# ELU subtraction of the attention layer moved wholly to GpSimd, with its per-half semaphores merged into one counter

A Trainium2 kernel in raw Bass, reviewed for correctness before it was run.

## The reference

~~~python
import numpy as np
import jax
import jax.numpy as jnp
def _softmax(x, axis=-1):
    return jax.nn.softmax(x, axis=axis)
def _gelu(x):
    return jax.nn.gelu(x, approximate=True)
def _silu(x):
    return jax.nn.silu(x)
def _sigmoid(x):
    return jax.nn.sigmoid(x)
def _layernorm(x, axis=-1, eps=1e-5):
    m = jnp.mean(x, axis=axis, keepdims=True)
    v = jnp.var(x, axis=axis, keepdims=True)
    return (x - m) / jnp.sqrt(v + eps)
def _scatter_add(tgt, idx, src, axis=0):
    return tgt.at[idx].add(src)
def _segment_sum(src, seg, n):
    return jax.ops.segment_sum(src, seg, n)
kernel_name = 'mk_adj_preln_d4_adj_512_fc15c1'
def setup_inputs(seed: int = 0):
    np.random.seed(seed)
    _w = jnp.asarray
    def _rec_inputs():
        import jax
        import jax.numpy as jnp
        _gk = jax.random.key(seed)
        x = 7.22e-05 + 1 * jax.random.normal(jax.random.fold_in(_gk, 1), (64, 256, 512), jnp.float32)
        _a = jax.random.bernoulli(jax.random.fold_in(_gk, 2), 0.125, (64, 256, 256))
        _a = jnp.logical_or(_a, jnp.swapaxes(_a, -1, -2))
        _a = jnp.logical_or(_a, jnp.eye(256, dtype=bool))
        _af = _a.astype(jnp.float32)
        _af = _af * jax.random.uniform(jax.random.fold_in(_gk, 3), (64, 256, 256), jnp.float32, 0.05, 1)
        adj = _af
        return x, adj
    x, adj = _rec_inputs()
    def _L0_gnn_setup():
        import jax, jax.numpy as jnp
        import numpy as np
        IN_F = 512
        OUT_F = 512
        ALPHA = 0.2
        NEG_INF = -9000000000000000.0
        key = jax.random.key(seed)
        k1, k2, k3, k4 = jax.random.split(key, 4)
        B, S = (8, 2048)
        hidden_state = jax.random.normal(k1, (B, S, IN_F), dtype=jnp.float32)
        adjacent_matrix = jax.random.uniform(k2, (B, S, S), dtype=jnp.float32)
        bound = 1.0 / np.sqrt(IN_F)
        W = jax.random.uniform(k3, (IN_F, OUT_F), dtype=jnp.float32, minval=-bound, maxval=bound)
        a_bound = 1.414 * np.sqrt(6.0 / (2 * OUT_F + 1))
        a = jax.random.uniform(k4, (2 * OUT_F, 1), dtype=jnp.float32, minval=-a_bound, maxval=a_bound)
        return {'hidden_state': hidden_state, 'adjacent_matrix': adjacent_matrix, 'W': W, 'a': a}
    _L0_gnn_all = _L0_gnn_setup()
    _L0_gnn_in = {k: v for k, v in _L0_gnn_all.items() if k in ('W', 'a', )}
    del _L0_gnn_all
    def _L1_gnn_setup():
        import jax, jax.numpy as jnp
        import numpy as np
        N = 8192
        F = 512
        C = 512
        key = jax.random.key(seed)
        k1, k2, k3 = jax.random.split(key, 3)
        X = jax.random.normal(k1, (1, N, F), dtype=jnp.float32)
        A = jax.random.uniform(k2, (1, N, N), dtype=jnp.float32)
        kernel = jax.random.normal(k3, (F, C), dtype=jnp.float32) * (1.0 / np.sqrt(F))
        bias = jnp.zeros((C,), dtype=jnp.float32)
        return {'X': X, 'A': A, 'kernel': kernel, 'bias': bias}
    _L1_gnn_all = _L1_gnn_setup()
    _L1_gnn_in = {k: v for k, v in _L1_gnn_all.items() if k in ('kernel', 'bias', )}
    del _L1_gnn_all
    def _L2_gnn_setup():
        import jax, jax.numpy as jnp
        import numpy as np
        key = jax.random.key(seed)
        k1, k2, k3 = jax.random.split(key, 3)
        B, N, F, D = (8, 2048, 512, 512)
        x = jax.random.normal(k1, (B, N, F), dtype=jnp.float32)
        a = jax.random.uniform(k2, (B, N, N), dtype=jnp.float32)
        kernel = jax.random.normal(k3, (F, D), dtype=jnp.float32) * (1.0 / np.sqrt(F))
        return {'x': x, 'a': a, 'kernel': kernel}
    _L2_gnn_all = _L2_gnn_setup()
    _L2_gnn_in = {k: v for k, v in _L2_gnn_all.items() if k in ('kernel', )}
    del _L2_gnn_all
    def _L3_gnn_setup():
        import jax, jax.numpy as jnp
        import numpy as np
        EPS = 1e-06
        key = jax.random.key(seed)
        k1, k2, k3 = jax.random.split(key, 3)
        B, N, F, O = (8, 4096, 512, 512)
        x = jax.random.normal(k1, (B, N, F), dtype=jnp.float32)
        adj = jax.random.uniform(k2, (B, N, N), dtype=jnp.float32)
        W = jax.random.normal(k3, (O, 2 * F), dtype=jnp.float32) * (1.0 / np.sqrt(2 * F))
        return {'x': x, 'adj': adj, 'W': W}
    _L3_gnn_all = _L3_gnn_setup()
    _L3_gnn_in = {k: v for k, v in _L3_gnn_all.items() if k in ('W', )}
    del _L3_gnn_all
    return {
        "x": x,
        "adj": adj,
        "L0_gnn_W": _L0_gnn_in["W"],
        "L0_gnn_a": _L0_gnn_in["a"],
        "L1_gnn_kernel": _L1_gnn_in["kernel"],
        "L1_gnn_bias": _L1_gnn_in["bias"],
        "L2_gnn_kernel": _L2_gnn_in["kernel"],
        "L3_gnn_W": _L3_gnn_in["W"],
    }
def reference(x, adj, L0_gnn_W, L0_gnn_a, L1_gnn_kernel, L1_gnn_bias, L2_gnn_kernel, L3_gnn_W):
    import jax
    import jax.numpy as jnp
    def _L0_gnn_ref(hidden_state, adjacent_matrix, W, a):
        import jax, jax.numpy as jnp
        import numpy as np
        IN_F = 512
        OUT_F = 512
        ALPHA = 0.2
        NEG_INF = -9000000000000000.0
        Wh = jnp.einsum('bsi,io->bso', hidden_state, W)
        Wh1 = Wh @ a[:OUT_F, :]
        Wh2 = Wh @ a[OUT_F:, :]
        e = Wh1 + jnp.swapaxes(Wh2, 1, 2)
        e = jax.nn.leaky_relu(e, negative_slope=ALPHA)
        attention = jnp.where(adjacent_matrix > 0.5, e, NEG_INF)
        attention = jax.nn.softmax(attention, axis=1)
        h_prime = jnp.einsum('bst,bto->bso', attention, Wh)
        return jax.nn.elu(h_prime)
    def _L1_gnn_ref(X, A, kernel, bias):
        import jax, jax.numpy as jnp
        import numpy as np
        N = 8192
        F = 512
        C = 512
        Ah = A + jnp.eye(A.shape[-1], dtype=A.dtype)[None, :, :]
        dh = jax.lax.rsqrt(jnp.sum(Ah, axis=-1))
        An = dh[:, :, None] * Ah * dh[:, None, :]
        out = jnp.einsum('bnm,bmf,fc->bnc', An, X, kernel) + bias
        return jax.nn.relu(out)
    def _L2_gnn_ref(x, a, kernel):
        import jax, jax.numpy as jnp
        import numpy as np
        t = jnp.einsum('bnm,bmf->bnf', a, x)
        out = jnp.einsum('bnf,fd->bnd', t, kernel)
        out = jax.nn.relu(out)
        mask = (jnp.sum((x != 0).astype(jnp.float32), axis=-1, keepdims=True) > 0).astype(jnp.float32)
        return out * mask
    def _L3_gnn_ref(x, adj, W):
        import jax, jax.numpy as jnp
        import numpy as np
        EPS = 1e-06
        deg = jnp.sum(adj, axis=-1, keepdims=True)
        agg = jnp.einsum('bij,bjf->bif', adj, x) / jnp.maximum(deg, EPS)
        cat = jnp.concatenate([x, agg], axis=2)
        out = jnp.einsum('bnf,of->bno', cat, W)
        return jax.nn.relu(out)
    h = jnp.maximum(_layernorm(x, axis=-1), 0.0)
    x = x + _L0_gnn_ref(h, adj, L0_gnn_W, L0_gnn_a)
    h = jnp.maximum(_layernorm(x, axis=-1), 0.0)
    x = x + _L1_gnn_ref(h, adj, L1_gnn_kernel, L1_gnn_bias)
    h = jnp.maximum(_layernorm(x, axis=-1), 0.0)
    x = x + _L2_gnn_ref(h, adj, L2_gnn_kernel)
    h = jnp.maximum(_layernorm(x, axis=-1), 0.0)
    x = x + _L3_gnn_ref(h, adj, L3_gnn_W)
    return x
_drawn_inputs = setup_inputs
def setup_inputs(seed=0):
    import zlib
    import numpy as np
    out = dict(_drawn_inputs(seed))
    spreads = {'L1_gnn_bias': (0.0, 0.1)}
    factors = {'L0_gnn_a': 3.369}
    for name, (base, spread) in spreads.items():
        noise = np.random.default_rng([zlib.crc32(name.encode()), seed]).standard_normal(out[name].shape)
        drawn = base * np.exp(spread * noise) if base else spread * noise
        out[name] = jnp.asarray(drawn.astype(out[name].dtype))
    for name, factor in factors.items():
        out[name] = (out[name] * factor).astype(out[name].dtype)
    return out
~~~

## The kernel before

This version passed the check below.

Parts that the change does not touch are left out, as marked.

~~~python
from contextlib import ExitStack
import concourse.bass as bass
from concourse import mybir
F32 = mybir.dt.float32
F32R = mybir.dt.float32r
ALU = mybir.AluOpType
ACT = mybir.ActivationFunctionType
AX = mybir.AxisListType
P = 128
LAYERS = 4
STREAMS = 4
MASKED = -9000000000000000.0
SLOPE = 0.2
LN_EPS = 1e-5
DEG_EPS = 1e-6
WEIGHTS = 5
class Schedule:
    def __init__(self, graphs):
        self.graphs = graphs
        self.turns = graphs // STREAMS
        self.rounds = LAYERS * self.turns + STREAMS - 1
        self.steps = STREAMS * self.rounds
# ... lines 23 to 28 left out
    def late(stream):
        return -stream % STREAMS
    def valid(self, k):
        s, r = k % STREAMS, k // STREAMS
        return 0 <= k < self.steps and 0 <= r - self.late(s) < LAYERS * self.turns
# ... lines 34 to 77 left out
def gnn_kernel(nc, x, adj, adj_t, w_all, a_vecs, bias, out):
    G, N, F = x.shape
    NT = N // P
    FT = F // P
    HALF = FT // NT
    plan = Schedule(G)
    L0, L1, L2, L3, L012 = (0,), (1,), (2,), (3,), (0, 1, 2)
    DOTS = 2 * NT
    with ExitStack() as ctx:
        def sb(name, shape, dt=F32):
            return ctx.enter_context(nc.sbuf_tensor(name, shape, dt))
        def sem(name):
            return ctx.enter_context(nc.semaphore(name))
# ... lines 91 to 97 left out
        v_cols = sb("v_cols", [P, 2, FT])
        xs = sb("xs", [P, STREAMS, NT, F])
        a_raw = sb("a_raw", [P, STREAMS, NT, N])
        a_hi = sb("a_hi", [P, STREAMS, NT, N], F32R)
        a_lo = sb("a_lo", [P, STREAMS, NT, N], F32R)
# ... lines 103 to 118 left out
        recip_rows = sb("recip_rows", [P, N])
        act_out = sb("act_out", [P, 2, NT, F])
        scores = sb("scores", [P, NT, N])
        mask_add = sb("mask_add", [P, NT, N])
# ... lines 123 to 137 left out
        T = ctx.enter_context(nc.psum_tensor("T", [P, FT, N], F32))
        O = ctx.enter_context(nc.psum_tensor("O", [P, 2, NT, F], F32))
        X = ctx.enter_context(nc.psum_tensor("X", [P, 2, F], F32))
        wh_rows = X[:, 0, 0:N]
        recip_psum = X[:, 0, 0:N]
        stage = [xs[:, 1], xs[:, 2], t_mean[:].rearrange("p (c f) n -> p c (f n)", c=HALF)]
        def half_weight(i):
            return i // 2, slice(HALF * (i % 2), HALF * (i % 2) + HALF)
        stage_in = [sem(f"stage_in{b}") for b in range(len(stage))]
        vectors_in, bias_in = sem("vectors_in"), sem("bias_in")
        x_loaded = [sem(f"x_loaded{b}") for b in range(2)]
        a_loaded = [sem(f"a_loaded{s}") for s in range(STREAMS)]
        rows_loaded = sem("rows_loaded")
        out_stored = [sem(f"out_stored{b}") for b in range(2)]
        w_hi_ready, w_lo_ready = sem("w_hi_ready"), sem("w_lo_ready")
        v_cols_ready, v_psum_ready, v_ready = sem("v_cols_ready"), sem("v_psum_ready"), sem("v_ready")
        ident_zero, ident_ready, minus_half_ready = sem("ident_zero"), sem("ident_ready"), sem("minus_half_ready")
        t_ready, o_ready = sem("t_ready"), sem("o_ready")
        wh_rows_ready, recip_psum_ready, ht_psum_ready = sem("wh_rows_ready"), sem("recip_psum_ready"), sem("ht_psum_ready")
        stats_ready, mv_ready, ln_parts_ready, ln_rstd_ready, ln_scale_ready, ln_ready = (
            sem("stats_ready"), sem("mv_ready"), sem("ln_parts_ready"), sem("ln_rstd_ready"), sem("ln_scale_ready"),
            sem("ln_ready"))
        h_ready, h_hi_ready, h_lo_ready, row_mask_ready = (
            sem("h_ready"), sem("h_hi_ready"), sem("h_lo_ready"), sem("row_mask_ready"))
        deg_ready, deg_one_ready, deg_rsqrt_ready, deg_floor_ready, deg_recip_ready = (
            sem("deg_ready"), sem("deg_one_ready"), sem("deg_rsqrt_ready"), sem("deg_floor_ready"), sem("deg_recip_ready"))
        diag_ready, ah_hi_ready, ah_lo_ready, a_hi_ready, a_lo_ready = (
            sem("diag_ready"), sem("ah_hi_ready"), sem("ah_lo_ready"), sem("a_hi_ready"), sem("a_lo_ready"))
        wh_ready, mask_ready, scores_ready, masked_ready, neg_ready, exp_ready, s_rec_ready, p_hi_ready, p_lo_ready = (
            sem("wh_ready"), sem("mask_ready"), sem("scores_ready"), sem("masked_ready"), sem("neg_ready"),
            sem("exp_ready"), sem("s_rec_ready"), sem("p_hi_ready"), sem("p_lo_ready"))
        t_hi_ready, t_lo_ready, mean_lo_ready, t_mean_ready, recip_rows_ready, ht_hi_ready, ht_lo_ready = (
            sem("t_hi_ready"), sem("t_lo_ready"), sem("mean_lo_ready"), sem("t_mean_ready"), sem("recip_rows_ready"),
            sem("ht_hi_ready"), sem("ht_lo_ready"))
        exp_out_ready, elu_neg_ready, affine_ready, relu_ready, dve_finished, elu_ready = (
            sem("exp_out_ready"), sem("elu_neg_ready"), sem("affine_ready"), sem("relu_ready"),
            sem("dve_finished"), [sem(f"elu_ready{n}") for n in range(NT)])
        def periods(eng):
            for j in range(plan.first, plan.loop_at):
                yield Period(plan, j, None)
            with eng.Fori(0, plan.loops) as turn:
                for j in range(plan.loop_at, plan.loop_at + plan.span):
                    yield Period(plan, j, turn)
            for j in range(plan.loop_at + plan.span * plan.loops, plan.last + 2):
                yield Period(plan, j, None)
        def wait(eng, semaphore, value):
            if isinstance(value, int) and value <= 0:
                return
            eng.wait_ge(semaphore, value)
        def tiles(dram, g):
            return dram[g].rearrange("(m p) f -> p m f", p=P)
        def graph_turn(step, every, ahead=0):
            return step.affine(lambda k: 16 * ((plan.graph(k) + ahead) // every + 1))
        def free_act_out(eng, k):
            for n in range(NT):
                wait(eng, elu_ready[n], k.done(2, layers=L0))
            wait(eng, dve_finished, k.done(2, per=NT))
            wait(eng, out_stored[k.odd], k.affine(lambda i: 16 * sum(
                plan.layer(e) == 3 for e in range(i - 1) if e % 2 == i % 2)))
        block = ctx.enter_context(nc.Block())
        @block.sync
        def _(sp):
            def load_half(i):
                w, c = half_weight(i)
                b = i % len(stage)
                if i >= len(stage):
                    sp.wait_ge(w_lo_ready, i - len(stage) + 1)
                sp.dma_start(stage[b], w_all[w].rearrange("(c p) n -> p c n", p=P)[:, c]).then_inc(stage_in[b], 16)
            sp.dma_start(x_in[:, 0], tiles(x, 0)).then_inc(x_loaded[0], 16)
            sp.dma_start(v_rows[:].rearrange("p v n -> p (v n)"),
                         a_vecs.rearrange("v n -> (v n)").partition_broadcast(P)).then_inc(vectors_in, 16)
            load_half(0)
            load_half(1)
            sp.dma_start(a_raw[:, 0], tiles(adj_t, 0)).then_inc(a_loaded[0], 16)
            sp.dma_start(a_rows[:], tiles(adj, 0)).then_inc(rows_loaded, 16)
            sp.dma_start(bias_rows[:], bias.partition_broadcast(P)).then_inc(bias_in, 16)
            load_half(2)
            sp.dma_start(x_in[:, 1], tiles(x, 1)).then_inc(x_loaded[1], 16)
            for g in range(1, STREAMS):
                s = -g % STREAMS
                sp.dma_start(a_raw[:, s], tiles(adj_t, g)).then_inc(a_loaded[s], 16)
            for step in periods(sp):
                if step.half is not None and step.half > 2:
                    load_half(step.half)
                done = step(-1)
                if done.layer == 3:
                    sp.wait_ge(dve_finished, done.done(per=NT))
                    sp.dma_start(tiles(out, done.graph()), act_out[:, done.odd]).then_inc(out_stored[done.stream % 2], 16)
                if done.layer == 0 and done.g0 + 2 < G:
                    sp.wait_ge(dve_finished, done.done(per=NT))
                    sp.dma_start(x_in[:, done.stream % 2], tiles(x, done.graph(2))).then_inc(x_loaded[done.stream % 2], 16)
                att = step(2)
                if att.layer == 0 and att.g0 + 1 < G:
                    sp.wait_ge(deg_ready, att.done(layers=L0))
                    sp.dma_start(a_rows[:], tiles(adj, att.graph(1))).then_inc(rows_loaded, 16)
                pre = step(3)
                if pre.layer == 2 and pre.g0 + STREAMS < G:
                    sp.wait_ge(a_lo_ready, pre.done(layers=L2))
                    sp.dma_start(a_raw[:, pre.stream], tiles(adj_t, pre.graph(STREAMS))).then_inc(a_loaded[pre.stream], 16)
            for b in range(2):
                sp.wait_ge(out_stored[b], 16 * (G // 2))
        @block.tensor
        def _(pe):
# ... lines 241 to 254 left out
            def transpose_h(k, half):
                if half == 1:
                    wait(pe, recip_rows_ready, k.done(-1, layers=L3))
                    wait(pe, scores_ready, k.done(-1, layers=L0, per=NT))
                for f in range(HALF * half, HALF * half + HALF):
                    for m in range(NT):
                        c = (f % HALF) * N + m * P
                        last = nc.tensor.transpose(X[:, 1 - half, c:c + P], h[:, k.odd, m, f * P:f * P + P], ident[:])
                last.then_inc(ht_psum_ready, 1)
            def gather(k):
# ... lines 265 to 269 left out
                if k.layer == 0:
                    wait(pe, p_lo_ready, k.done(layers=L0, per=NT))
                    m_hi, m_lo = p_hi, p_lo
                else:
# ... lines 274 to 291 left out
            def spread(k):
                wait(pe, scores_ready, k.done(1, layers=L0, per=NT))
                wait(pe, recip_rows_ready, k.done(1, layers=L3))
                wait(pe, ht_lo_ready, k.done(2, layers=L3, per=2))
                if k.layer == 0:
                    wait(pe, wh_ready, k.done(layers=L0, per=DOTS))
                    columns, rows, ready = wh[:, k.g0 % 2, 0], wh_rows, wh_rows_ready
                else:
                    wait(pe, deg_recip_ready, k.done(layers=L0))
                    columns, rows, ready = deg_recip[:, k.stream], recip_psum, recip_psum_ready
                for m in range(NT):
                    last = nc.tensor.transpose(rows[:, m * P:m * P + P], columns[:, m:m + 1].to_broadcast([P, P]), ident[:])
                last.then_inc(ready, 1)
            def project(k):
# ... lines 306 to 308 left out
                for n in range(NT):
                    c = slice(n * P, n * P + P)
                    wait(pe, dve_finished, k.done(2, per=NT, part=n))
                    for b in range(2):
                        if n == 0:
# ... lines 314 to 316 left out
                        parts = [(t_hi[:, k.odd, f, c], t_lo[:, k.odd, f, c], w_hi[:, w, f], w_lo[:, w, f])
                                 for f in range(HALF * b, HALF * b + HALF)]
                        last = product(O[:, k.odd, n], parts, start=b == 0, stop=b == 1 and k.layer != 3)
                    if k.layer == 3:
                        if n == 0:
                            wait(pe, ht_hi_ready, k.done(layers=L3, per=2))
                            wait(pe, ht_lo_ready, k.done(layers=L3, per=2))
                        parts = [(ht_hi[:, f, c], ht_lo[:, f, c], w_hi[:, 3, f], w_lo[:, 3, f]) for f in range(FT)]
                        last = product(O[:, k.odd, n], parts, start=False)
                    last.then_inc(o_ready, 1)
            for step in periods(pe):
                if step(2).layer in (0, 3):
                    spread(step(2))
                if step(1).valid:
                    gather(step(1))
                if step(0).valid:
                    project(step(0))
                if step(1).layer == 3:
                    transpose_h(step(1), 1)
        def flat_blocks(t):
            flat = t.rearrange("p m n -> p (m n)")
            diag = t.rearrange("p m (b c) -> p (m b) c", b=NT)[:, 0:NT * NT:NT + 1]
            return diag, flat[:, P:NT * N - P]
        @block.scalar
        def _(act):
# ... lines 342 to 346 left out
            def spread_recip(k):
                wait(act, recip_psum_ready, k.done(layers=L3))
                wait(act, mean_lo_ready, k.done(1, layers=L3, per=2))
                nc.scalar.copy(recip_rows[:], recip_psum).then_inc(recip_rows_ready, 1)
            def finish(k):
                if k.layer == 0:
                    for n in range(NT):
                        wait(act, o_ready, k.done(per=NT, part=n))
                        if n == 0:
                            free_act_out(act, k)
                        nc.scalar.activation(act_out[:, k.odd, n], O[:, k.odd, n], ACT.Exp).then_inc(exp_out_ready, 1)
                    for n in range(NT):
                        wait(act, exp_out_ready, k.done(layers=L0, per=NT, part=n))
                        nc.scalar.activation(act_out[:, k.odd, n], act_out[:, k.odd, n], ACT.Relu, bias=1.0,
                                             scale=-1.0).then_inc(elu_neg_ready, 1)
                if k.layer == 2:
                    for n in range(NT):
                        wait(act, o_ready, k.done(per=NT, part=n))
                        if n == 0:
                            free_act_out(act, k)
                            wait(act, row_mask_ready, k.done(layers=L2))
                        nc.scalar.activation(act_out[:, k.odd, n], O[:, k.odd, n], ACT.Relu,
                                             scale=row_mask[:, k.stream, n:n + 1]).then_inc(relu_ready, 1)
            def gather(k):
                wait(act, o_ready, k.done(2, per=NT))
                if k.layer == 3:
                    wait(act, o_ready, k.done_by_last(3, per=NT))
                    transposed(k, 0)
                    for b in range(2):
                        wait(act, t_mean_ready, k.done(layers=L3, per=2, part=b))
                        c = slice(HALF * b, HALF * b + HALF)
                        nc.scalar.copy(t_hi[:, k.odd, c], t_mean[:, c]).then_inc(t_hi_ready, 1)
                    return
                for b in range(2):
                    wait(act, t_ready, k.done(per=2, part=b))
                    c = slice(HALF * b, HALF * b + HALF)
                    nc.scalar.copy(t_hi[:, k.odd, c], T[:, c]).then_inc(t_hi_ready, 1)
            def transposed(k, half):
                wait(act, ht_psum_ready, k.done(layers=L3, per=2, part=half))
                nc.scalar.copy(ht_hi[:, HALF * half:HALF * half + HALF],
                               X[:, 1 - half].rearrange("p (f n) -> p f n", f=HALF)).then_inc(ht_hi_ready, 1)
            def exps(k):
                wait(act, neg_ready, k.done(layers=L0))
                for m in range(NT):
                    nc.scalar.activation(scores[:, m], scores[:, m], ACT.Exp, bias=s_neg[:, m:m + 1],
                                         accum_out=s_sum[:, m:m + 1]).then_inc(exp_ready, 1)
            def prepare(k):
                if k.layer == 1:
                    diag, rest = flat_blocks(a_hi[:, k.stream])
                    raw_diag, raw_rest = flat_blocks(a_raw[:, k.stream])
                    wait(act, t_ready, k.done(8, per=2))
                    wait(act, a_loaded[k.stream], graph_turn(k, STREAMS))
                    nc.scalar.copy(rest, raw_rest).then_inc(ah_hi_ready, 1)
                    wait(act, diag_ready, k.done(layers=L1))
                    nc.scalar.copy(diag, a_diag[:]).then_inc(ah_hi_ready, 1)
                if k.layer == 2:
                    diag, _ = flat_blocks(a_hi[:, k.stream])
                    raw_diag, _ = flat_blocks(a_raw[:, k.stream])
                    wait(act, t_ready, k.done(4, per=2))
                    nc.scalar.copy(diag, raw_diag).then_inc(a_hi_ready, 1)
            def activate(k):
                wait(act, ln_ready, k.done())
                wait(act, h_lo_ready, k.done(2, per=NT))
                wait(act, wh_ready, k.done(2, layers=L0, per=DOTS))
                wait(act, ht_psum_ready, k.done(2, layers=L3, per=2))
                source = x_in[:, k.g0 % 2] if k.layer == 0 else xs[:, k.stream]
                for m in range(NT):
                    scale, shift = ln_scale[:, k.odd, m:m + 1], ln_bias[:, k.odd, m:m + 1]
                    total = h_sum[:, k.stream, m:m + 1] if k.layer == 2 else None
                    nc.scalar.activation(h[:, k.odd, m], source[:, m], ACT.Relu, bias=shift, scale=scale,
                                         accum_out=total).then_inc(h_ready, 1)
            for step in periods(act):
                if step(2).layer == 3:
                    spread_recip(step(2))
                if step(2).layer in (1, 2, 3):
                    activate(step(2))
                if step(-1).valid:
                    finish(step(-1))
                if step(2).layer == 0:
                    exps(step(2))
                if step(3).layer == 0:
                    activate(step(3))
                if step(1).valid:
                    gather(step(1))
                if step(1).layer == 3:
                    transposed(step(1), 1)
                if step(3).valid:
                    prepare(step(3))
                if step.half is not None:
                    split_weight(step.half)
        @block.vector
        def _(dve):
            def split_weight(i):
                w, c = half_weight(i)
                dve.wait_ge(w_hi_ready, i + 1)
                nc.vector.tensor_tensor(w_lo[:, w, c], stage[i % len(stage)], w_hi[:, w, c].bitcast(F32),
                                        ALU.subtract).then_inc(w_lo_ready, 1)
            def weight_vectors():
                dve.wait_ge(vectors_in, 16)
# ... lines 446 to 457 left out
            def high_part(k):
                wait(dve, t_ready, k.done(2, per=2))
                for m in range(NT):
                    wait(dve, h_ready, k.done(per=NT, part=m))
                    nc.vector.tensor_copy(h_hi[:, k.odd, m], h[:, k.odd, m]).then_inc(h_hi_ready, 1)
            def add_mask(k):
                wait(dve, wh_ready, k.done(layers=L0, per=DOTS))
                wait(dve, a_loaded[k.stream], graph_turn(k, STREAMS))
                nc.vector.tensor_scalar(mask_add[:], a_raw[:, k.stream], 0.5, MASKED, ALU.is_le,
                                        ALU.mult).then_inc(mask_ready, 1)
            def finish(k):
                if k.layer in (1, 3):
                    free_act_out(dve, k)
                if k.layer == 1 and k.turn is None:
                    dve.wait_ge(bias_in, 16)
                for n in range(NT):
                    here, psum, state = act_out[:, k.odd, n], O[:, k.odd, n], xs[:, k.stream, n]
                    if k.layer != 2:
                        wait(dve, o_ready, k.done(per=NT, part=n))
                    if k.layer == 0:
                        wait(dve, exp_out_ready, k.done(layers=L0, per=NT, part=n))
                        nc.vector.scalar_tensor_tensor(state, psum, 0.0, x_in[:, k.g0 % 2, n], ALU.max,
                                                       ALU.add).then_inc(dve_finished, 1)
                    if k.layer == 1:
                        nc.vector.scalar_tensor_tensor(here, psum, deg_rsqrt[:, k.stream, n:n + 1], bias_rows[:],
                                                       ALU.mult, ALU.add).then_inc(affine_ready, 1)
                    if k.layer == 2:
                        wait(dve, relu_ready, k.done(layers=L2, per=NT, part=n))
                        nc.vector.tensor_tensor(state, here, state, ALU.add).then_inc(dve_finished, 1)
                    if k.layer == 3:
                        nc.vector.scalar_tensor_tensor(here, psum, 0.0, state, ALU.max, ALU.add).then_inc(dve_finished, 1)
                if k.layer == 1:
                    for n in range(NT):
                        wait(dve, affine_ready, k.done(layers=L1, per=NT, part=n))
                        nc.vector.scalar_tensor_tensor(xs[:, k.stream, n], act_out[:, k.odd, n], 0.0,
                                                       xs[:, k.stream, n], ALU.max, ALU.add).then_inc(dve_finished, 1)
            def subtract_elu(k):
                wait(dve, dve_finished, k.done(per=NT, part=1))
                wait(dve, elu_neg_ready, k.done(layers=L0, per=NT, part=1))
                nc.vector.tensor_tensor(xs[:, k.stream, 1], xs[:, k.stream, 1], act_out[:, k.odd, 1],
                                        ALU.subtract).then_inc(elu_ready[1], 1)
            def mask_scores(k):
                wait(dve, mask_ready, k.done(layers=L0))
                wait(dve, wh_rows_ready, k.done(layers=L0))
                for m in range(NT):
                    nc.vector.scalar_tensor_tensor(scores[:, m], wh_rows, wh[:, k.g0 % 2, 1, m:m + 1], mask_add[:, m],
                                                   ALU.add, ALU.add).then_inc(scores_ready, 1)
                wait(dve, scores_ready, k.done(layers=L0, per=NT))
                nc.vector.scalar_tensor_tensor(scores[:], scores[:], SLOPE, scores[:], ALU.mult,
                                               ALU.max).then_inc(masked_ready, 1)
                wait(dve, masked_ready, k.done(layers=L0))
                nc.vector.tensor_reduce(s_neg[:], scores[:], AX.X, ALU.max, negate=True).then_inc(neg_ready, 1)
            def softmax_parts(k):
                wait(dve, exp_ready, k.done(layers=L0, per=NT))
                nc.vector.reciprocal(s_rec[:], s_sum[:]).then_inc(s_rec_ready, 1)
                wait(dve, s_rec_ready, k.done(layers=L0))
                wait(dve, t_ready, k.done_by_last(0, per=2))
                for m in range(NT):
                    nc.vector.tensor_scalar(p_hi[:, m], scores[:, m], s_rec[:, m:m + 1], None,
                                            ALU.mult).then_inc(p_hi_ready, 1)
                for m in range(NT):
                    wait(dve, p_hi_ready, k.done(layers=L0, per=NT, part=m))
                    nc.vector.scalar_tensor_tensor(p_lo[:, m], scores[:, m], s_rec[:, m:m + 1],
                                                   p_hi[:, m].bitcast(F32), ALU.mult, ALU.subtract).then_inc(p_lo_ready, 1)
            def gather(k):
                if k.layer == 3:
# ... lines 524 to 530 left out
                for b in range(2):
                    c = slice(HALF * b, HALF * b + HALF)
                    whole = t_mean if k.layer == 3 else T
                    wait(dve, t_hi_ready, k.done(per=2, part=b))
                    nc.vector.tensor_tensor(t_lo[:, k.odd, c], whole[:, c], t_hi[:, k.odd, c].bitcast(F32),
                                            ALU.subtract).then_inc(mean_lo_ready if k.layer == 3 else t_lo_ready, 1)
                if k.layer == 3:
                    transposed(k, 0)
            def transposed(k, half):
                c = slice(HALF * half, HALF * half + HALF)
                wait(dve, ht_hi_ready, k.done(layers=L3, per=2, part=half))
                nc.vector.tensor_tensor(ht_lo[:, c], X[:, 1 - half].rearrange("p (f n) -> p f n", f=HALF),
                                        ht_hi[:, c].bitcast(F32), ALU.subtract).then_inc(ht_lo_ready, 1)
            def degrees(k):
                wait(dve, rows_loaded, k.affine(lambda i: 16 * (plan.graph(i) + 1)))
                nc.vector.tensor_reduce(deg[:, k.stream], a_rows[:], AX.X, ALU.add).then_inc(deg_ready, 1)
                wait(dve, deg_ready, k.done(layers=L0))
                nc.vector.tensor_scalar(deg_floor[:, k.stream], deg[:, k.stream], DEG_EPS, None,
                                        ALU.max).then_inc(deg_floor_ready, 1)
                nc.vector.tensor_scalar(deg_one[:, k.stream], deg[:, k.stream], 1.0, None,
                                        ALU.add).then_inc(deg_one_ready, 1)
                wait(dve, deg_floor_ready, k.done(layers=L0))
                nc.vector.reciprocal(deg_recip[:, k.stream], deg_floor[:, k.stream]).then_inc(deg_recip_ready, 1)
            def statistics(k):
                if k.layer == 0:
                    source = x_in[:, k.g0 % 2]
                    wait(dve, x_loaded[k.g0 % 2], graph_turn(k, 2))
                else:
                    source = xs[:, k.stream]
                for m in range(NT):
                    if k.layer == 1:
                        wait(dve, elu_ready[m], k.done(4, layers=L0))
                    elif k.layer > 1:
                        wait(dve, dve_finished, k.done(4, per=NT, part=m))
                    nc.vector.bn_stats(ln_stats[:, k.odd, m], source[:, m]).then_inc(stats_ready, 1)
                wait(dve, stats_ready, k.done(per=NT))
                nc.vector.memset(carrier[:], 0.0)
                for m in range(NT):
                    nc.vector.bn_aggr(ln_mv[:, k.odd, m], ln_stats[:, k.odd, m]).then_inc(mv_ready, 1)
                wait(dve, mv_ready, k.done(per=NT))
                nc.vector.tensor_scalar(ln_var[:, k.odd], ln_mv[:, k.odd, :, 1], LN_EPS, None,
                                        ALU.add).then_inc(ln_parts_ready, 1)
                nc.vector.tensor_scalar(ln_neg_mean[:, k.odd], ln_mv[:, k.odd, :, 0], -1.0, None,
                                        ALU.mult).then_inc(ln_parts_ready, 1)
            def prepare(k):
                if k.layer == 1:
                    diag, rest = flat_blocks(a_lo[:, k.stream])
                    hi_diag, hi_rest = flat_blocks(a_hi[:, k.stream].bitcast(F32))
                    raw_diag, raw_rest = flat_blocks(a_raw[:, k.stream])
                    wait(dve, ah_hi_ready, k.done(1, layers=L1, per=2))
                    nc.vector.tensor_tensor(a_diag[:], raw_diag, ident[:].unsqueeze(1).to_broadcast([P, NT, P]),
                                            ALU.add).then_inc(diag_ready, 1)
                    wait(dve, ah_hi_ready, k.done(layers=L1, per=2, part=0))
                    nc.vector.tensor_tensor(rest, raw_rest, hi_rest, ALU.subtract).then_inc(ah_lo_ready, 1)
                    wait(dve, ah_hi_ready, k.done(layers=L1, per=2, part=1))
                    nc.vector.tensor_tensor(diag, a_diag[:], hi_diag, ALU.subtract).then_inc(ah_lo_ready, 1)
                if k.layer == 2:
                    diag, _ = flat_blocks(a_lo[:, k.stream])
                    hi_diag, _ = flat_blocks(a_hi[:, k.stream].bitcast(F32))
                    raw_diag, _ = flat_blocks(a_raw[:, k.stream])
                    wait(dve, a_hi_ready, k.done(layers=L2))
                    nc.vector.tensor_tensor(diag, raw_diag, hi_diag, ALU.subtract).then_inc(a_lo_ready, 1)
            def dots(k):
                for m in range(NT):
                    wait(dve, h_ready, k.done(per=NT, part=m))
                    for v in range(2):
                        n = 2 * m + v
                        wait(dve, wh_ready, k.done(layers=L0, per=DOTS, part=n - 2) if n >= 2
                             else k.done(1, layers=L0, per=DOTS))
                        nc.vector.tensor_tensor_reduce(
                            out=(scores, mask_add)[v][:].rearrange("p m n -> p (m n)"), in0=h[:, k.odd, m],
                            in1=v_rows[:, v], scale=1.0, scalar=0.0, op0=ALU.mult, op1=ALU.add,
                            accum_out=wh[:, k.g0 % 2, v, m:m + 1]).then_inc(wh_ready, 1)
# ... lines 604 to 607 left out
            for step in periods(dve):
# ... lines 609 to 611 left out
                    statistics(step(3))
                if step.j == plan.first:
                    weight_vectors()
                if step(2).layer in (1, 2, 3):
                    high_part(step(2))
                if step(-1).valid:
                    finish(step(-1))
                if step(3).layer in (2, 3):
                    statistics(step(3))
                if step(2).layer == 0:
                    softmax_parts(step(2))
                if step(3).layer == 0:
                    dots(step(3))
                if step(1).valid:
                    gather(step(1))
                if step(3).layer == 0:
                    high_part(step(3))
                    add_mask(step(3))
                if step(-1).layer == 0:
                    subtract_elu(step(-1))
                if step(3).layer == 1:
                    statistics(step(3))
                if step(2).layer == 2:
                    mask_rows(step(2))
                if step(1).layer == 3:
                    transposed(step(1), 1)
                if step(2).layer == 0:
                    degrees(step(2))
                if step(3).valid:
                    prepare(step(3))
                if step.half is not None:
                    split_weight(step.half)
        @block.gpsimd
        def _(pool):
            nc.gpsimd.memset(ident[:], 0.0).then_inc(ident_zero, 1)
            nc.gpsimd.memset(minus_half[:], -0.5).then_inc(minus_half_ready, 1)
            pool.wait_ge(ident_zero, 1)
            nc.gpsimd.affine_select(out=ident[:], in_=ident[:], compare_op=ALU.not_equal, fill=1.0, base=0,
                                    pattern=[[-1, P]], channel_multiplier=1).then_inc(ident_ready, 1)
            pool.wait_ge(minus_half_ready, 1)
            def subtract_elu(k):
                wait(pool, dve_finished, k.done(per=NT, part=0))
                wait(pool, elu_neg_ready, k.done(layers=L0, per=NT, part=0))
                nc.gpsimd.tensor_tensor(xs[:, k.stream, 0], xs[:, k.stream, 0], act_out[:, k.odd, 0],
                                        ALU.subtract).then_inc(elu_ready[0], 1)
            def degrees(k):
                wait(pool, deg_one_ready, k.done(layers=L0))
                nc.gpsimd.tensor_tensor(deg_rsqrt[:, k.stream], deg_one[:, k.stream], minus_half[:],
                                        ALU.pow).then_inc(deg_rsqrt_ready, 1)
            def normalise(k):
                b = k.odd
                wait(pool, h_ready, k.done(2, per=NT))
                wait(pool, ln_parts_ready, k.done(per=2))
                rstd, rstd_ready = (ln_rstd, ln_rstd_ready) if k.layer == 1 else (ln_scale, ln_scale_ready)
                nc.gpsimd.tensor_tensor(rstd[:, b], ln_var[:, b], minus_half[:], ALU.pow).then_inc(rstd_ready, 1)
                if k.layer == 1:
                    wait(pool, deg_rsqrt_ready, k.done(4, layers=L0))
                    wait(pool, ln_rstd_ready, k.done(layers=L1))
                    nc.gpsimd.tensor_tensor(ln_scale[:, b], ln_rstd[:, b], deg_rsqrt[:, k.stream],
                                            ALU.mult).then_inc(ln_scale_ready, 1)
                wait(pool, ln_scale_ready, k.done())
                nc.gpsimd.tensor_tensor(ln_bias[:, b], ln_neg_mean[:, b], ln_scale[:, b], ALU.mult).then_inc(ln_ready, 1)
            def low_part(k):
                b = k.odd
                for m in range(NT):
                    wait(pool, h_ready, k.done(per=NT, part=m))
                    wait(pool, h_hi_ready, k.done(per=NT, part=m))
                    wait(pool, t_ready, k.done(2, per=2))
                    nc.gpsimd.tensor_tensor(h_lo[:, b, m], h[:, b, m], h_hi[:, b, m].bitcast(F32),
                                            ALU.subtract).then_inc(h_lo_ready, 1)
            for step in periods(pool):
                if step(3).layer == 0:
                    normalise(step(3))
                if step(2).layer in (1, 2, 3):
                    low_part(step(2))
                if step(-1).layer == 0:
                    subtract_elu(step(-1))
                if step(3).layer in (1, 2, 3):
                    normalise(step(3))
                if step(3).layer == 0:
                    low_part(step(3))
                if step(2).layer == 0:
                    degrees(step(2))
def kernel(x, adj, L0_gnn_W, L0_gnn_a, L1_gnn_kernel, L1_gnn_bias, L2_gnn_kernel, L3_gnn_W):
    import numpy as np
    import concourse.bacc as bacc
    from concourse.bass_utils import run_bass_kernel_spmd
    x, adj = np.asarray(x), np.asarray(adj)
    w3_t = np.asarray(L3_gnn_W).T
    f = x.shape[-1]
    arrays = {
        "x": np.ascontiguousarray(x),
        "adj": np.ascontiguousarray(adj),
        "adj_t": np.ascontiguousarray(adj.transpose(0, 2, 1)),
        "w_all": np.ascontiguousarray(np.stack([np.asarray(L0_gnn_W), np.asarray(L1_gnn_kernel),
# ... lines 707 to 711 left out
    aps = {n: nc.dram_tensor(n, a.shape, F32, kind="ExternalInput").ap() for n, a in arrays.items()}
    out = nc.dram_tensor("out", x.shape, F32, kind="ExternalOutput").ap()
# ... lines 714 to 717 left out
~~~

## The change

The first layer's ELU is built as max(h, 0) plus the residual, minus relu(1 − exp(h)). The subtraction was split between GpSimd for row tile 0 and the Vector engine for row tile 1, each with its own semaphore. This version gives both tiles to GpSimd in a `finish` function, which shortens the Vector queue, and it counts them on a single `elu_ready` semaphore with NT increments per layer-0 step. The waits in `free_act_out` and `statistics` are rewritten for that count, and an unused name in the scalar `prepare` is dropped.

~~~diff
--- before.py
+++ after.py
@@ -170,9 +170,9 @@
             sem("t_hi_ready"), sem("t_lo_ready"), sem("mean_lo_ready"), sem("t_mean_ready"), sem("recip_rows_ready"),
             sem("ht_hi_ready"), sem("ht_lo_ready"))
         exp_out_ready, elu_neg_ready, affine_ready, relu_ready, dve_finished, elu_ready = (
             sem("exp_out_ready"), sem("elu_neg_ready"), sem("affine_ready"), sem("relu_ready"),
-            sem("dve_finished"), [sem(f"elu_ready{n}") for n in range(NT)])
+            sem("dve_finished"), sem("elu_ready"))
         def periods(eng):
             for j in range(plan.first, plan.loop_at):
                 yield Period(plan, j, None)
             with eng.Fori(0, plan.loops) as turn:
@@ -188,10 +188,9 @@
             return dram[g].rearrange("(m p) f -> p m f", p=P)
         def graph_turn(step, every, ahead=0):
             return step.affine(lambda k: 16 * ((plan.graph(k) + ahead) // every + 1))
         def free_act_out(eng, k):
-            for n in range(NT):
-                wait(eng, elu_ready[n], k.done(2, layers=L0))
+            wait(eng, elu_ready, k.done(2, layers=L0, per=NT))
             wait(eng, dve_finished, k.done(2, per=NT))
             wait(eng, out_stored[k.odd], k.affine(lambda i: 16 * sum(
                 plan.layer(e) == 3 for e in range(i - 1) if e % 2 == i % 2)))
         block = ctx.enter_context(nc.Block())
@@ -392,9 +391,9 @@
                                          accum_out=s_sum[:, m:m + 1]).then_inc(exp_ready, 1)
             def prepare(k):
                 if k.layer == 1:
                     diag, rest = flat_blocks(a_hi[:, k.stream])
-                    raw_diag, raw_rest = flat_blocks(a_raw[:, k.stream])
+                    _, raw_rest = flat_blocks(a_raw[:, k.stream])
                     wait(act, t_ready, k.done(8, per=2))
                     wait(act, a_loaded[k.stream], graph_turn(k, STREAMS))
                     nc.scalar.copy(rest, raw_rest).then_inc(ah_hi_ready, 1)
                     wait(act, diag_ready, k.done(layers=L1))
@@ -490,13 +489,8 @@
                     for n in range(NT):
                         wait(dve, affine_ready, k.done(layers=L1, per=NT, part=n))
                         nc.vector.scalar_tensor_tensor(xs[:, k.stream, n], act_out[:, k.odd, n], 0.0,
                                                        xs[:, k.stream, n], ALU.max, ALU.add).then_inc(dve_finished, 1)
-            def subtract_elu(k):
-                wait(dve, dve_finished, k.done(per=NT, part=1))
-                wait(dve, elu_neg_ready, k.done(layers=L0, per=NT, part=1))
-                nc.vector.tensor_tensor(xs[:, k.stream, 1], xs[:, k.stream, 1], act_out[:, k.odd, 1],
-                                        ALU.subtract).then_inc(elu_ready[1], 1)
             def mask_scores(k):
                 wait(dve, mask_ready, k.done(layers=L0))
                 wait(dve, wh_rows_ready, k.done(layers=L0))
                 for m in range(NT):
@@ -558,9 +552,9 @@
                 else:
                     source = xs[:, k.stream]
                 for m in range(NT):
                     if k.layer == 1:
-                        wait(dve, elu_ready[m], k.done(4, layers=L0))
+                        wait(dve, elu_ready, k.done(4, layers=L0, per=NT, part=m))
                     elif k.layer > 1:
                         wait(dve, dve_finished, k.done(4, per=NT, part=m))
                     nc.vector.bn_stats(ln_stats[:, k.odd, m], source[:, m]).then_inc(stats_ready, 1)
                 wait(dve, stats_ready, k.done(per=NT))
@@ -626,10 +620,8 @@
                     gather(step(1))
                 if step(3).layer == 0:
                     high_part(step(3))
                     add_mask(step(3))
-                if step(-1).layer == 0:
-                    subtract_elu(step(-1))
                 if step(3).layer == 1:
                     statistics(step(3))
                 if step(2).layer == 2:
                     mask_rows(step(2))
@@ -648,13 +640,15 @@
             pool.wait_ge(ident_zero, 1)
             nc.gpsimd.affine_select(out=ident[:], in_=ident[:], compare_op=ALU.not_equal, fill=1.0, base=0,
                                     pattern=[[-1, P]], channel_multiplier=1).then_inc(ident_ready, 1)
             pool.wait_ge(minus_half_ready, 1)
-            def subtract_elu(k):
-                wait(pool, dve_finished, k.done(per=NT, part=0))
-                wait(pool, elu_neg_ready, k.done(layers=L0, per=NT, part=0))
-                nc.gpsimd.tensor_tensor(xs[:, k.stream, 0], xs[:, k.stream, 0], act_out[:, k.odd, 0],
-                                        ALU.subtract).then_inc(elu_ready[0], 1)
+            def finish(k):
+                if k.layer == 0:
+                    for n in range(NT):
+                        wait(pool, dve_finished, k.done(per=NT, part=n))
+                        wait(pool, elu_neg_ready, k.done(layers=L0, per=NT, part=n))
+                        nc.gpsimd.tensor_tensor(xs[:, k.stream, n], xs[:, k.stream, n], act_out[:, k.odd, n],
+                                                ALU.subtract).then_inc(elu_ready, 1)
             def degrees(k):
                 wait(pool, deg_one_ready, k.done(layers=L0))
                 nc.gpsimd.tensor_tensor(deg_rsqrt[:, k.stream], deg_one[:, k.stream], minus_half[:],
                                         ALU.pow).then_inc(deg_rsqrt_ready, 1)
@@ -683,10 +677,10 @@
                 if step(3).layer == 0:
                     normalise(step(3))
                 if step(2).layer in (1, 2, 3):
                     low_part(step(2))
-                if step(-1).layer == 0:
-                    subtract_elu(step(-1))
+                if step(-1).valid:
+                    finish(step(-1))
                 if step(3).layer in (1, 2, 3):
                     normalise(step(3))
                 if step(3).layer == 0:
                     low_part(step(3))
~~~

## The check

The check is the build for the chip, then a run in the instruction-level simulator with its race detector on. The run must end, and the outputs must be finite and agree with the reference within bounds. The ways it can end:

A. it passes
B. a data race: two accesses to the same memory (SBUF, PSUM or DRAM) that nothing orders, a PSUM bank conflict among them
C. a semaphore race: a wait that different increments can meet, or an increment or clear that is not ordered with a wait and can change what the wait sees
D. deadlock or hang: instructions wait on each other for ever, whether the build finds the cycle, the simulator stops, or the run times out
E. NaN or inf turns up in an output or on the way
F. wrong values: finite, but they differ from the reference by more than the check allows
G. a read of memory that was never written or still holds another tile's data, or an access out of bounds
H. the build refuses the kernel: no space, an operand or instruction that the hardware rules do not allow, or a check of the builder such as low-precision accumulation
I. the chip stops the program with an error

## The review, before the run

N = 256, so NT = 2. Streams start late by 0, 3, 2 and 1 rounds, so layer 0 falls on steps 0, 7, 10, 13, 16, 23 and so on. That is four per sixteen steps, and a layer-0 step k is followed by its own layer 1 at k + 4.

**elu_ready counts (most at stake).** Only GpSimd increments it, n = 0 then n = 1, two per layer-0 step. That makes 128 over 64 graphs.
- `statistics` waits `k.done(4, layers=L0, per=NT, part=m)`. For layer 1, k − 4 is that graph's layer-0 step. With c layer-0 steps done, the values are 2c − 1 for m = 0 and 2c for m = 1. These are exactly the increments after tile 0 and tile 1.
- The same form, with layers, per and part, is used for `affine_ready`, and a back count with part is used for `dve_finished`.
- `free_act_out` waits `k.done(2, layers=L0, per=NT)`, which is 2 × (layer-0 steps up to k − 2). In the register loop the value grows linearly, by 8 per 16 steps.
- One in-order producer means a wait cannot be met by the wrong increment. All visible indexed uses of the old list are gone.

**xs[:, stream, 1].** The Vector engine writes it in `finish`, then GpSimd reads and rewrites it after `wait(pool, dve_finished, k.done(per=NT, part=n))`. The Vector engine next touches it in `bn_stats`, behind the `elu_ready` wait for m = 1. Scalar `activate` reads it after `ln_ready`, which follows from those statistics. The layer-1 residual add on the Vector engine comes later in its queue than that wait. The weight staging in `xs[:, 1]` and `xs[:, 2]` is already ordered before the Vector layer-0 write, and GpSimd waits for that write.

**act_out.** Scalar writes the exp and then relu(1 − exp). GpSimd reads each tile after `wait(pool, elu_neg_ready, ... part=n)`. The next writer of that parity is step k + 2, through `free_act_out` on either Scalar or Vector, and both tiles are now in its count.

**Lost ordering on Vector.** The removed function made Vector wait for `elu_neg_ready` of tile 1. In the visible code `statistics(step(3))` for layer 1 follows directly and always runs in the same period, because step(−1) in layer 0 implies step(3) in layer 1. Its wait for tile 1 reaches the same Scalar instruction through GpSimd. Nothing stands between the two places. The Trainium skill's VectorE page says a same-engine read after write needs a semaphore; the dependency now crosses engines and has one.

**GpSimd to GpSimd.** The GPSIMD page warns that one core may run ahead of another. Each subtraction is elementwise on its own partitions, and the two tiles are disjoint, so no core reads what another wrote.

**Deadlock.** In period j GpSimd runs `low_part(step(2))`, then `finish(step(-1))`, then `normalise(step(3))`.
- `low_part` needs `h_hi_ready` from Vector `high_part(step(2))`, which comes before Vector `finish`. It also needs a gather from the previous period.
- `finish` needs Vector `finish` and Scalar `finish`. Both come before the Vector layer-1 statistics and need no later GpSimd work. Scalar's own `free_act_out` asks only for step k − 2, which GpSimd finished two periods earlier.
- The softmax work that Vector does first needs Scalar `exps`, which follows Scalar `finish` and does not wait for the subtraction. There is no cycle.
- At the tail, the periods run to `plan.last + 1`, so step(−1) reaches the last step.

**Build.** GpSimd touches only SBUF here. Shapes and dtypes equal those of the old tile-0 instruction. The scalar layer-1 branch no longer names `raw_diag` and does not use it; the layer-2 branch still defines its own. One semaphore fewer is allocated.

**Numerics.** The same fp32 subtraction runs on another engine, and the tile-0 version already passed there.

The place that deserves the least trust is the `part=m` wait in `statistics`, because the body of `done` is not shown. Its other uses pin the meaning down.

Chances: A 94%, B 2%, C 1%, D 1%, E 0.3%, F 0.7%, G 0.3%, H 0.5%, I 0.2%.

Forecast: A

## The result

The version passed the check.

## Which parts matter

Each of these was run through the same check:

- the change without its part at lines 396 to 498 (from `raw_diag, raw_rest = flat_blocks(a_raw[:, k.stream])`) of the kernel before: passed the check

## Why

The version passed, so the run ended with no race reported and the outputs agreed with the reference. The explanation below comes from the printed code. The slips named were not run.

**The merged counter.** `elu_ready` now has one producer. GpSimd `finish` runs n = 0, then n = 1, each with `.then_inc(elu_ready, 1)`. After c layer-0 steps it holds 2c.
- The consumer in `statistics` is `wait(dve, elu_ready, k.done(4, layers=L0, per=NT, part=m))`. For a layer-1 step this asks for 2c − 1 before `bn_stats` of tile 0 and 2c before tile 1.
- With one in-order producer, only the matching increment can bring the counter to that value.
- If `per=NT` had been forgotten, the wait would ask for about c against a counter that runs to 2c. Vector could then read a tile of `xs` before GpSimd had subtracted from it.

**Reuse of `act_out`.** GpSimd now reads both tiles of `act_out[:, k.odd]`. The next step of that parity is k + 2.
- Stream lateness of 0, 3, 2 and 1 rounds puts layer 0 on steps such as 16, 23, 26 and 29. Steps 18 and 31 are then layer 2, written by Scalar. Steps 25 and 28 are layer 3, written by Vector.
- Both writers go through `free_act_out`, where `wait(eng, elu_ready, k.done(2, layers=L0, per=NT))` needs both tiles.
- A count without `per=NT` would make this wait ask too little. In the printed code the layer-1 `statistics` wait also stands before these writes: directly in the Vector queue, and for Scalar through `ln_ready` and `activate`.

**Read and write of `xs` across engines.** Vector writes the tile with `dve_finished`, and GpSimd waits `k.done(per=NT, part=n)` on it. Scalar's relu(1 − exp) is covered by `elu_neg_ready` with the same part. Vector returns to the tile only behind the `statistics` wait. Its layer-1 residual add stands four periods later in the same queue.

**Place in the GpSimd queue.** In one period `finish(step(-1))` stands before the `normalise(step(3))` call for layers 1 to 3. When step(−1) is layer 0, step(3) is layer 1 of the same stream. `normalise` waits on `ln_parts_ready`, which Vector raises at the end of `statistics`, and `statistics` waits on `elu_ready`. Had `finish` stood after `normalise`, GpSimd would wait in `normalise` for Vector, and Vector would wait for the later `finish`: a deadlock. The printed order avoids it.

**The wait taken off Vector.** `subtract_elu` on Vector held the queue until `elu_neg_ready` of tile 1. The next Vector work in such a period is the layer-1 `statistics`, whose tile-1 wait implies the same Scalar instruction through GpSimd.

**The part left out.** The run without the edits at lines 396 to 498 also passed. Those edits are the `_` in place of `raw_diag` and the deletion of Vector's `subtract_elu` body. Without them an unused name and an uncalled function remain, so they are tidying only.

**Not settled.** No run takes out the counter change, the `free_act_out` wait or the GpSimd loop alone. The body of `done` is not printed; its meaning is inferred from its other uses. Whether the kernel became faster is not shown.

## On a chip

The pass does not show the timing on a chip: the Trainium skill's SBUF page says a Vector instruction with two SBUF inputs contends with a GpSimd instruction that reads SBUF, and GpSimd now does both subtractions. The order of accesses rests on semaphores in the code and not on timing. No chip run is shown.

## The review in hindsight

The forecast was right. The deciding step was the count "2c − 1 for m = 0 and 2c for m = 1", tied to one in-order producer. It closes both the race and the semaphore-race suspicion for the merged counter. The second useful step was to ask what the removed Vector instruction had been ordering, and to find that the following `statistics` wait reaches the same Scalar instruction through GpSimd.

The deadlock argument listed the GpSimd order and checked what `low_part` and `finish` need. It could have stated more directly that `finish` must stand before the layer-1 `normalise`, since progress depends on that ordering in the queue. The review rightly named the unseen body of `done` as the remaining doubt.

## What to carry to other kernels

When several semaphores are merged into one counter, check that a single in-order producer raises it, and recompute every wait with the new number of increments per step. When work moves to another engine, list what the removed instruction's waits had ordered on the old queue and find the line that now does it. Then check that the work stands in the new queue before anything that depends on its result through a third party.
